# A change to a kernel

A Trainium2 kernel in Tile for eight cores. Each change is traced through the code before it is run; then its result is given, and at the end why.

## The inputs

From the reference program:

~~~python
kernel_name = 'mk_seq_postln_d1_jaxref_r4_da0119'
~~~

The reference program's inputs, by name, type and shape, before any split over the cores:

~~~text
L0_attn_x: bfloat16 [8, 512, 256]
L0_attn_sf_w: bfloat16 [256, 256]
L0_attn_sf_b: bfloat16 [256]
L0_attn_mask: bfloat16 [256, 256]
L0_attn_wq: bfloat16 [256, 256]
L0_attn_bq: bfloat16 [256]
L0_attn_wk: bfloat16 [256, 256]
L0_attn_bk: bfloat16 [256]
L0_attn_wv: bfloat16 [256, 256]
L0_attn_bv: bfloat16 [256]
L0_attn_wo: bfloat16 [256, 256]
L0_attn_bo: bfloat16 [256]
L0_attn_ff1_w: bfloat16 [1024, 256]
L0_attn_ff1_b: bfloat16 [1024]
L0_attn_ff2_w: bfloat16 [256, 1024]
L0_attn_ff2_b: bfloat16 [256]
L0_attn_g1: bfloat16 [256]
L0_attn_b1: bfloat16 [256]
L0_attn_g2: bfloat16 [256]
L0_attn_b2: bfloat16 [256]
L0_attn_g3: bfloat16 [256]
L0_attn_b3: bfloat16 [256]
L0_ffn_centroids: bfloat16 [8, 256]
L0_ffn_ln_g: bfloat16 [8, 256]
L0_ffn_ln_b: bfloat16 [8, 256]
L0_ffn_w1: bfloat16 [8, 1024, 256]
L0_ffn_b1: bfloat16 [8, 1024]
L0_ffn_w2: bfloat16 [8, 256, 1024]
L0_ffn_b2: bfloat16 [8, 256]
~~~

## The kernel

This version passes the check below. Parts that the changes do not touch are left out, as marked.

~~~python
import numpy as np
import concourse.bass as bass
from concourse import mybir
from concourse.libnrt import PhysicalAddress, get_dma_mask_from_physical, logical_to_physical_core_id
F32 = mybir.dt.float32
BF = mybir.dt.bfloat16
F16 = mybir.dt.float16
ALU = mybir.AluOpType
ACTF = mybir.ActivationFunctionType
AX = mybir.AxisListType
ALL = ("core_a", "core_b", "hbm")
GROUPS = [list(range(8))]
CAP = 128
SP = 256
def input_shard_spec():
    return {
        "L0_attn_x": (ALL, None, None),
        "L0_attn_ff1_w": (ALL, None),
        "L0_attn_ff2_w": (None, ALL),
        "L0_ffn_w1": (ALL, None, None),
        "L0_ffn_w2": (ALL, None, None),
        "L0_ffn_ln_g": (ALL, None),
        "L0_ffn_ln_b": (ALL, None),
        "L0_ffn_b1": (ALL, None),
    }
def kernel(tc, ins, outs):
    nc = tc.nc
    I = {k.replace("L0_attn_", "").replace("L0_ffn_", "e_"): v[:] for k, v in ins.items()}
    out = outs[0]
    with (
        tc.sbuf_pool(name="keep", bufs=1) as kp,
        tc.sbuf_pool(name="work", bufs=2) as wk,
        tc.psum_pool(name="ps", bufs=1) as ps,
        tc.manual_schedule(engines={mybir.EngineType.PE, mybir.EngineType.DVE, mybir.EngineType.Activation}),
    ):
        ring = [list(range(8)), 0]
        by_dve, by_act, no_one = [[0, 1, 2], 0], [[3, 4, 5, 6], 0], [[7], 0]
        def set_ring(ids):
            ring[0], ring[1] = ids, 0
        def bank(shape, dt, name, ring=ring):
            b = ring[0][ring[1] % len(ring[0])]
            ring[1] += 1
            return ps.tile(shape, dt, name=name, tag="b%d" % b)
        xb = kp.tile([128, 4, 256], BF, name="xb")
        xsrc = I["x"][0].rearrange("(t p) f -> p t f", p=128)
        def load_nat(name, eng):
            t = kp.tile([128, 2, 256], BF, name="n_" + name)
            eng.dma_start(out=t[:], in_=I[name].rearrange("(o p) i -> p o i", p=128))
            return t
        def load_vecs(tile_, names, eng):
            r0 = 0
            for n in names:
                src = I[n]
                src = src.rearrange("(r f) -> r f", f=128) if len(src.shape) == 1 else src.rearrange("e (r f) -> (e r) f", f=128)
                k = src.shape[0]
                eng.dma_start(out=tile_[r0:r0 + k, :], in_=src)
                r0 += k
        zrow = kp.tile([1, 512], BF, name="zrow")
        nc.gpsimd.memset(zrow[:], 0.0)
        ident = kp.tile([128, 128], BF, name="ident")
# ... lines 61 to 63 left out
        vr0 = kp.tile([4, 128], BF, name="vr0")
# ... lines 65 to 68 left out
        rowb = kp.tile([1, 2, 256], BF, name="rowb")
        nc.sync.dma_start(out=rowb[:, 0, :], in_=I["sf_b"].unsqueeze(0))
        row2 = kp.tile([2, 1, 256], BF, name="row2")
        sfw_n = load_nat("sf_w", nc.sync)
        msk_n = load_nat("mask", nc.sync)
        wq_n = load_nat("wq", nc.sync)
        wk_n = load_nat("wk", nc.sync)
        wv_n = load_nat("wv", nc.sync)
        eps_t = kp.tile([128, 1], F32, name="eps_t")
        nc.gpsimd.memset(eps_t[:], 1e-5)
        ones1 = kp.tile([2, 128], BF, name="ones1")
        nc.gpsimd.memset(ones1[:], 1.0)
        vrA = kp.tile([8, 128], BF, name="vrA")
        load_vecs(vrA, ["g2", "b2", "bq", "bk"], nc.gpsimd)
        ARR = np.zeros((128, 16), np.float32)
# ... lines 84 to 89 left out
        cst = kp.tile([128, 16], F32, name="cst")
        nc.gpsimd.dma_start(out=cst[:], in_=cst_d[:])
        vrB = kp.tile([30, 128], BF, name="vrB")
        load_vecs(vrB, ["e_ln_g", "e_ln_b", "sf_b", "bo", "ff2_b", "e_b1", "g3", "b3", "ff1_b"], nc.gpsimd)
        w1_n = kp.tile([128, 8, 256], BF, name="w1_n", tag="A")
        nc.sync.dma_start(out=w1_n[:], in_=I["e_w1"][0].rearrange("(c p) d -> p c d", p=128))
        w2_n = kp.tile([128, 2, 1024], BF, name="w2_n", tag="B")
        nc.sync.dma_start(out=w2_n[:], in_=I["e_w2"][0].rearrange("(o p) f -> p o f", p=128))
        cen_n = kp.tile([8, 256], BF, name="cen_n")
        nc.sync.dma_start(out=cen_n[:], in_=I["e_centroids"])
        ff1_n = kp.tile([128, 256], BF, name="ff1_n")
        nc.sync.dma_start(out=ff1_n[:], in_=I["ff1_w"])
        ff2_n = kp.tile([128, 2, 128], BF, name="ff2_n")
# ... lines 103 to 107 left out
        f2_bc = kp.tile([128, 256], BF, name="f2_bc")
        nc.sync.dma_start(out=f2_bc[:], in_=I["ff2_b"].unsqueeze(0).broadcast_to([128, 256]))
        eb2 = kp.tile([8, 256], BF, name="eb2")
        nc.sync.dma_start(out=eb2[:], in_=I["e_b2"])
        mean_w = kp.tile([128, 128], BF, name="mean_w")
        nc.gpsimd.memset(mean_w[:], 1.0 / 256)
        caus = kp.tile([128, 128], BF, name="caus")
# ... lines 115 to 117 left out
        va = kp.tile([128, 4, 16, 32], BF, name="va")
        nc.gpsimd.memset(va[:, :, :, 17:32], 0.0)
        nc.gpsimd.memset(va[:, :, :, 16:17], 1.0)
        act_copy, dve_copy = nc.scalar.copy, nc.vector.tensor_copy
        def warm(n, ring=ring):
            if n:
                junk = bank([128, 4, 128], F32, "junk", ring)
                for _ in range(n):
                    nc.tensor.matmul(junk[:], lhsT=ident[:], rhs=ident[:].unsqueeze(1).broadcast_to([128, 4, 128]),
                                     start=True, stop=True)
        def ln_bn(src_of):
            sts = []
            for i in range(2):
                st = wk.tile([128, 6], F32, name="st", bufs=4)
                nc.vector.bn_stats(out=st[:], in_=src_of(i))
                sts.append(st)
            return sts
        def ln_mv(sts, name):
            mv = wk.tile([128, 2, 2], F32, name="mv_" + name, bufs=2)
            for i in range(2):
                nc.vector.bn_aggr(out=mv[:, i, :], in_=sts[i][:])
            return mv
        def ln_stats(src_of, name):
            return ln_mv(ln_bn(src_of), name)
        def ln_sd(mv, name):
            sd = wk.tile([128, 2], F32, name="sd_" + name, bufs=2)
            nc.scalar.activation(out=sd[:], in_=mv[:, :, 1], func=ACTF.Sqrt, bias=eps_t[:], scale=1.0)
            return sd
        def ln_apply(src_of, mv, sd, name):
            rs = wk.tile([128, 2], F32, name="rs_" + name, bufs=2)
            nc.vector.reciprocal(out=rs[:], in_=sd[:])
            xhs = []
            for i in range(2):
                xh = wk.tile([128, 256], BF, name="xh", bufs=4)
                nc.vector.tensor_scalar(out=xh[:], in0=src_of(i), scalar1=mv[:, i, 0:1], scalar2=rs[:, i:i + 1],
                                        op0=ALU.subtract, op1=ALU.mult)
                xhs.append(xh)
            return xhs
        def ln_apply2(src_of, mv, sd, name):
            rs = wk.tile([128, 2], F32, name="rs_" + name, bufs=2)
            nc.vector.reciprocal(out=rs[:], in_=sd[:])
            nb = wk.tile([128, 1], F32, name="nb_" + name, bufs=2)
            xhs = [wk.tile([128, 256], BF, name="xh", bufs=4) for _ in range(2)]
            nc.vector.scalar_tensor_tensor(out=nb[:], in0=mv[:, 0, 0:1], scalar=-1.0, in1=rs[:, 0:1], op0=ALU.mult, op1=ALU.mult)
            nc.vector.tensor_scalar(out=xhs[1][:], in0=src_of(1), scalar1=mv[:, 1, 0:1], scalar2=rs[:, 1:2],
                                    op0=ALU.subtract, op1=ALU.mult)
            nc.scalar.activation(out=xhs[0][:], in_=src_of(0), func=ACTF.Identity, scale=rs[:, 0:1], bias=nb[:])
            return xhs
        def pair_T(xhs, dst, h, g, b, dve=True):
            trs = [bank([128, 256], BF, "tr") for _ in range(2)]
            for k in range(2):
# ... lines 169 to 171 left out
            def evac():
                for k in range(2):
                    d = dst[:, k, h * 256:(h + 1) * 256]
                    if k and dve:
                        nc.vector.tensor_scalar(out=d, in0=trs[k][:], scalar1=g(k), scalar2=b(k), op0=ALU.mult, op1=ALU.add)
                    else:
                        nc.scalar.activation(out=d, in_=trs[k][:], func=ACTF.Identity, scale=g(k), bias=b(k))
            return evac
        def weight_T(nat, ring=ring):
            tr = bank([128, 2, 256], BF, "trw", ring)
            for k in range(2):
                for o in range(2):
                    nc.tensor.transpose(out=tr[:, k, o * 128:(o + 1) * 128], in_=nat[:, o, k * 128:(k + 1) * 128],
                                        identity=ident[:])
            return tr
        def weight_out(tr, name, copy):
            wt = kp.tile([128, 2, 256], BF, name="t_" + name)
            copy(out=wt[:], in_=tr[:])
            return wt
        def vec_T(rows, n, ring=ring):
            tr = bank([128, n], BF, "trv", ring)
            nc.tensor.transpose(out=tr[:], in_=rows[:], identity=ident[0:n, 0:n])
            return tr
        def vec_out(tr, n, name):
            c = kp.tile([128, n], F32, name=name)
            nc.vector.tensor_copy(out=c[:], in_=tr[:])
            return c
        def bias_bank(brow, name, ring=ring):
            acc = bank([128, 2, 256], F32, name, ring)
            nc.tensor.matmul(acc[:], lhsT=ones1[0:1], rhs=rowb[:, brow:brow + 1, :].broadcast_to([1, 2, 256]),
                             start=True, stop=True)
            return acc
        def add_mm(dst, lhsT, rhs):
            nc.tensor.matmul(dst, lhsT=lhsT, rhs=rhs, start=False, stop=True, skip_group_check=True)
        lnT = kp.tile([128, 2, 512], BF, name="ln1T", tag="lnT_a")
        xp = lambda h: (lambda i: xb[:, 2 * h + i])
        accs1 = [ps.tile([128, 2, 256], F32, name="acc1", tag="b%d" % b) for b in (7, 6)]
        x1p = lambda h: (lambda i: accs1[h][:, i, :])
        set_ring([0, 1, 2, 3, 4, 5])
        for h in range(2):
            nc.tensor.matmul(accs1[h][:].rearrange("p t f -> p (t f)"), lhsT=zrow[:, 0:128], rhs=zrow[:], start=True, stop=True)
        for h in range(2):
            for i in range(2):
                add_mm(accs1[h][:, i, :], ident[:], xb[:, 2 * h + i, :])
        xbT = kp.tile([128, 2, 512], BF, name="xbT")
        trx = bank([128, 2, 512], BF, "trx")
        for t in range(4):
            for k in range(2):
                nc.tensor.transpose(out=trx[:, k, t * 128:(t + 1) * 128], in_=xb[:, t, k * 128:(k + 1) * 128], identity=ident[:])
        for k in range(2):
            act_copy(out=xbT[:, k, :], in_=trx[:, k, :])
        mv0 = ln_stats(xp(0), "a0")
        mv1 = ln_stats(xp(1), "a1")
        sd0, sd1 = ln_sd(mv0, "a0"), ln_sd(mv1, "a1")
        xh0 = ln_apply(xp(0), mv0, sd0, "a0")
        trv0 = vec_T(vr0, 4)
        for h in range(2):
            add_mm(accs1[h][:], ones1[0:1], rowb[:, 0:1, :].broadcast_to([1, 2, 256]))
        g1c, b1c = (lambda k: c0[:, k:k + 1]), (lambda k: c0[:, 2 + k:3 + k])
        ev0 = pair_T(xh0, lnT, 0, g1c, b1c, dve=False)
        c0 = vec_out(trv0, 4, "c0")
        W_n = kp.tile([128, 2, 256], BF, name="W_n")
        nc.vector.tensor_tensor(out=W_n[:], in0=sfw_n[:], in1=msk_n[:], op=ALU.mult)
        xh1 = ln_apply(xp(1), mv1, sd1, "a1")
        trs = weight_T(W_n)
        sfT = weight_out(trs, "sf", dve_copy)
        ev1 = pair_T(xh1, lnT, 1, g1c, b1c)
        ev0()
        ev1()
        def sf_mm(h, accs1=accs1):
            for i in range(2):
                t = 2 * h + i
                for k in range(2):
                    add_mm(accs1[h][:, i, :], lnT[:, k, t * 128:(t + 1) * 128], sfT[:, k, :])
# ... lines 246 to 250 left out
        trq = weight_T(wq_n)
        wqT = weight_out(trq, "wq", act_copy)
        xh0 = ln_apply(x1p(0), mv0, sd0, "b0")
        trA = vec_T(vrA, 8)
        trk = weight_T(wk_n)
        sd1 = ln_sd(mv1, "b1")
        wkT = weight_out(trk, "wk", act_copy)
        wvT = weight_out(weight_T(wv_n), "wv", act_copy)
        warm(2)
        cA = vec_out(trA, 8, "cA")
        xh1 = ln_apply(x1p(1), mv1, sd1, "b1")
        q4b = kp.tile([128, 2], F32, name="q4b")
        nc.vector.tensor_scalar(out=q4b[:], in0=cA[:, 4:6], scalar1=0.25, scalar2=None, op0=ALU.mult)
        kb1 = kp.tile([128, 2], F32, name="kb1")
        nc.vector.tensor_scalar(out=kb1[:], in0=cA[:, 6:8], scalar1=cst[:, 1:2], scalar2=None, op0=ALU.mult)
        ln2T = kp.tile([128, 2, 512], BF, name="ln2T", tag="lnT_b")
        g2c, b2c = (lambda k: cA[:, k:k + 1]), (lambda k: cA[:, 2 + k:3 + k])
        WL = 4096 + 16
        wp = kp.tile([128, WL], BF, name="wp", tag="D")
        w1t = kp.tile([128, 2, 1024], BF, name="w1t", tag="H")
        def w1_T(k, ring=ring):
            trb = bank([128, 1024], BF, "trb", ring)
            for c in range(8):
                nc.tensor.transpose(out=trb[:, c * 128:(c + 1) * 128], in_=w1_n[:, c, k * 128:(k + 1) * 128],
                                    identity=ident[:])
            return trb
        def w1_block(k, ring, copy):
            trb = w1_T(k, ring)
            copy(out=w1t[:, k, :], in_=trb[:])
        def w2_T(h, ring=ring):
            trb = bank([128, 1024], BF, "trb2", ring)
            for cc in range(4):
                for o in range(2):
                    c = 4 * h + cc
                    nc.tensor.transpose(out=trb[:, cc * 256 + o * 128:cc * 256 + (o + 1) * 128],
                                        in_=w2_n[:, o, c * 128:(c + 1) * 128], identity=ident[:])
            return trb
        def w2_block(h, ring, copy):
            trb = w2_T(h, ring)
            copy(out=wp[:, 2048 + h * 1024:2048 + (h + 1) * 1024], in_=trb[:])
        pair_T(xh0, ln2T, 0, g2c, b2c, dve=False)()
        ev1 = pair_T(xh1, ln2T, 1, g2c, b2c)
        set_ring([0, 1, 3])
# ... lines 294 to 296 left out
        ffp = kp.tile([128, 528], BF, name="ffp")
        def ff_block():
            trf = bank([128, 512], BF, "trf", by_dve)
            for k in range(2):
                nc.tensor.transpose(out=trf[:, k * 128:(k + 1) * 128], in_=ff1_n[:, k * 128:(k + 1) * 128], identity=ident[:])
            for o in range(2):
                nc.tensor.transpose(out=trf[:, 256 + o * 128:256 + (o + 1) * 128], in_=ff2_n[:, o, :], identity=ident[:])
            nc.vector.tensor_copy(out=ffp[:, 0:512], in_=trf[:])
        ct = kp.tile([128, 2, 8], BF, name="ct")
        cf = kp.tile([128, 2, 8], F32, name="cf")
        ch = kp.tile([128, 2, 16], BF, name="ch")
        ch2 = kp.tile([128, 2, 16], BF, name="ch2")
        cwf = kp.tile([128, 6, 8], F32, name="cwf")
        cw = kp.tile([128, 6, 16], BF, name="cw")
        def c_T():
            trc = bank([128, 2, 8], BF, "trcen", by_dve)
            for k in range(2):
                nc.tensor.transpose(out=trc[:, k, :], in_=cen_n[:, k * 128:(k + 1) * 128], identity=ident[0:8, 0:8])
            nc.vector.tensor_copy(out=ct[:], in_=trc[:])
        def c_center():
            pm = bank([128, 1, 8], F32, "pm", by_dve)
            for k in range(2):
                nc.tensor.matmul(pm[:, 0, :], lhsT=mean_w[:], rhs=ct[:, k, :], start=(k == 0), stop=(k == 1))
            nc.vector.tensor_tensor(out=cf[:], in0=ct[:], in1=pm[:].broadcast_to([128, 2, 8]), op=ALU.subtract)
            nc.gpsimd.tensor_copy(out=ch[:, :, 0:8], in_=cf[:])
            nc.gpsimd.tensor_tensor(out=ch[:, :, 8:16], in0=cf[:], in1=ch[:, :, 0:8], op=ALU.subtract)
            nc.gpsimd.tensor_scalar(out=ch2[:], in0=ch[:], scalar1=2.0, scalar2=None, op0=ALU.mult)
        def c_weights(lbc):
            pw = bank([128, 6, 16], F32, "pw", by_dve)
            nc.tensor.matmul(pw[:].rearrange("p a b -> p (a b)"), lhsT=zrow[:, 0:128], rhs=zrow[:, 0:96], start=True, stop=True)
            for o in range(2):
                add_mm(pw[:, 0, :], ff2_n[:, o, :], ch[:, o, :])
                for k in range(2):
                    add_mm(pw[:, 1 + k, :], W_n[:, o, k * 128:(k + 1) * 128], ch[:, o, :])
                    add_mm(pw[:, 3 + k, :], wo_n[:, o, k * 128:(k + 1) * 128], ch[:, o, :])
                for n in range(3):
                    add_mm(pw[0:1, 5, :], lbc[:, 2 + 2 * n + o:3 + 2 * n + o], ch[:, o, :])
            nc.vector.tensor_copy(out=cwf[:], in_=pw[:, :, 0:8])
            nc.vector.tensor_tensor(out=cwf[:], in0=cwf[:], in1=pw[:, :, 8:16], op=ALU.add)
            nc.gpsimd.tensor_copy(out=cw[:, :, 0:8], in_=cwf[:])
            nc.gpsimd.tensor_tensor(out=cw[:, :, 8:16], in0=cwf[:], in1=cw[:, :, 0:8], op=ALU.subtract)
            nc.gpsimd.tensor_copy(out=ffp[:, 512:528], in_=cw[:, 0, :])
        def w_vec():
            cB = vec_out(vec_T(vrB, 30, by_dve), 30, "cB")
            lbc = kp.tile([128, 8], BF, name="lbc")
            nc.vector.tensor_copy(out=lbc[:], in_=cB[:, 2:10])
            return cB, lbc
        def w_scale():
            for k in range(2):
                nc.gpsimd.tensor_scalar(out=wp[:, k * 1024:(k + 1) * 1024], in0=w1t[:, k, :], scalar1=cB[:, k:k + 1],
                                        scalar2=None, op0=ALU.mult)
        def w_bias(cB, lbc):
            pb1 = bank([128, 8], F32, "pb1", by_dve)
            for c in range(8):
                for k in range(2):
                    nc.tensor.matmul(pb1[:, c:c + 1], lhsT=w1t[:, k, c * 128:(c + 1) * 128], rhs=lbc[:, k:k + 1],
                                     start=(k == 0), stop=(k == 1))
            b1f = kp.tile([128, 8], F32, name="b1f")
            nc.vector.tensor_tensor(out=b1f[:], in0=pb1[:], in1=cB[:, 10:18], op=ALU.add)
            nc.vector.tensor_copy(out=wp[:, 4096:4104], in_=b1f[:])
            nc.vector.tensor_tensor(out=wp[:, 4104:4112], in0=b1f[:], in1=wp[:, 4096:4104], op=ALU.subtract)
        def w_send():
            ffa = kp.tile([128, 8, 528], BF, name="ffa")
            wa = kp.tile([128, 8, WL], BF, name="wa")
            with tc.collective(replica_groups=GROUPS, shared_outs=[ffa[:], wa[:]], sems=2) as cc:
                m0, m1 = cc.sems
                inc0 = cc.remote_dma_broadcast_einops(ffa[:], ffp[:], remote_sem=m0, repeat="R p f -> S p R f")
                inc1 = cc.remote_dma_broadcast_einops(wa[:], wp[:], remote_sem=m1, repeat="R p f -> S p R f")
                cc.wait_inc(m0, inc0, acquire=[ffa[:]])
                cc.wait_inc(m1, inc1, acquire=[wa[:]])
            return ffa, wa
        qT = kp.tile([128, 2, 512], BF, name="qT", tag="I")
        kTm = kp.tile([128, 2, 2, 512], BF, name="kTm", tag="F")
        def qk(o, which, ring=ring):
            pq = bank([128, 512], F32, "pq", ring)
            for k in range(2):
                nc.tensor.matmul(pq[:], lhsT=(wqT if which == "q" else wkT)[:, k, o * 128:(o + 1) * 128], rhs=ln2T[:, k, :],
                                 start=(k == 0), stop=(k == 1))
            if which == "q":
                nc.scalar.activation(out=qT[:, o, :], in_=pq[:], func=ACTF.Identity, scale=0.25, bias=q4b[:, o:o + 1])
            elif which == "k0":
                nc.vector.tensor_scalar(out=kTm[:, 0, o, :], in0=pq[:], scalar1=cA[:, 6 + o:7 + o], scalar2=cst[:, 0:1],
                                        op0=ALU.add, op1=ALU.mult)
            else:
                nc.scalar.activation(out=kTm[:, 1, o, :], in_=pq[:], func=ACTF.Identity, scale=cst[:, 1:2],
                                     bias=kb1[:, o:o + 1])
        def v_proj(hh, copy, ring):
            pv = bias_bank(1, "pv", ring)
            for i in range(2):
                t = 2 * hh + i
                for k in range(2):
                    add_mm(pv[:, i, :], ln2T[:, k, t * 128:(t + 1) * 128], wvT[:, k, :])
            copy(out=va[:, 2 * hh:2 * hh + 2, :, 0:16], in_=pv[:].rearrange("p t (h d) -> p t h d", d=16))
        ctxn = kp.tile([128, 4, 256], BF, name="ctxn")
        rounds, chunk_p = {}, {}
        def open_round(r):
            att = kp.tile([128, 4096], BF, name="att", tag="att%d" % (r % 2))
            rounds[r] = (att[:, 0:2048].rearrange("p (h k q) -> p h k q", h=4, k=4),
                         att[:, 2048:4096].rearrange("p (h q) -> p h q", h=4))
            if r % 2 == 0:
                chunk_p[r // 2] = kp.tile([128, 4, 2, 256], BF, name="attp", tag="attp%d" % (r // 2))
        def score_mm(c, par, dst, j, kc, q0):
            nc.tensor.matmul(dst, lhsT=kTm[32 * j:32 * j + 32, par, c, kc * 128:(kc + 1) * 128],
                             rhs=qT[32 * j:32 * j + 32, c, q0:q0 + dst.shape[1]], start=True, stop=True)
        def scores(r, dj, oj):
            aD, aO = rounds[r]
# ... lines 403 to 419 left out
        def scores_kc1(c, js):
            pt = {j: bank([128, 2, 256], F32, "sp", by_act) for j in js}
            for par in range(2):
                for j in js:
                    score_mm(c, par, pt[j][:, par, :], j, 1, 256)
            for j in js:
                nc.scalar.activation(out=chunk_p[c][:, j], in_=pt[j][:], func=ACTF.Relu)
        def av(r, qcs, cx, js=(0, 1, 2, 3)):
            aD, aO = rounds[r]
            c, par = r // 2, r % 2
            for j in js:
                h = 8 * c + 2 * j + par
                for qi, qc in enumerate(qcs):
                    for kc in range(qc + 1):
                        if kc == qc:
                            lhs = aD[:, j, kc, :]
                        elif kc == 0:
                            lhs = aO[:, j, (qc - 1) * 128:qc * 128]
                        elif kc == 2:
                            lhs = aO[:, j, 384:512]
                        else:
                            lhs = chunk_p[c][:, j, par, (qc - 2) * 128:(qc - 1) * 128]
                        nc.tensor.matmul(cx[:, qi, j, :], lhsT=lhs, rhs=va[:, kc, h, :], start=(kc == 0), stop=(kc == qc))
        def norm_steps(r, qcs, cx):
            c, par, n = r // 2, r % 2, len(qcs)
            rec = wk.tile([128, n, 4, 1], F32, name="rec%d" % n, bufs=2)
            nc.vector.tensor_scalar(out=rec[:], in0=cx[:, :, :, 16:17], scalar1=1e-9, scalar2=None, op0=ALU.add)
            yield
            nc.vector.reciprocal(out=rec[:], in_=rec[:])
            yield
            dst = ctxn[:, qcs[0]:qcs[0] + n, c * 128:(c + 1) * 128].rearrange("p t (j s d) -> p t j s d", s=2, d=16)
            nc.vector.tensor_tensor(out=dst[:, :, :, par, :], in0=cx[:, :, :, 0:16],
                                    in1=rec[:].broadcast_to([128, n, 4, 16]), op=ALU.mult)
            yield
        def norm(r, qcs, cx):
            for _ in norm_steps(r, qcs, cx):
                pass
        def cx_tile(b, n):
            return ps.tile([128, n, 4, 32], F32, name="cx", tag="b%d" % b)
        ctxT = kp.tile([128, 2, 512], BF, name="ctxT")
        def ctx_T(c, hh):
            tr = bank([128, 2, 128], BF, "trc", by_act)
            for i in range(2):
                nc.tensor.transpose(out=tr[:, i, :], in_=ctxn[:, 2 * hh + i, c * 128:(c + 1) * 128], identity=ident[:])
            nc.scalar.copy(out=ctxT[:, c, hh * 256:(hh + 1) * 256].rearrange("p (t q) -> p t q", t=2), in_=tr[:])
        pacc = {}
        def x2_start(t):
            pacc[t] = ps.tile([128, 256], F32, name="acc2", tag="b%d" % PB[t])
            nc.tensor.matmul(pacc[t][:], lhsT=ones1[0:2], rhs=row2[:, 0, :], start=True, stop=True)
            add_mm(pacc[t][:], ident[:], xb[:, t, :])
        def x2_sf(h):
            for t in (2 * h, 2 * h + 1):
                for k in range(2):
                    add_mm(pacc[t][:], lnT[:, k, t * 128:(t + 1) * 128], sfT[:, k, :])
        def x2_wo(h):
            for t in (2 * h, 2 * h + 1):
                for c in range(2):
                    add_mm(pacc[t][:], ctxT[:, c, t * 128:(t + 1) * 128], woT[:, c, :])
        ALLQ = (0, 1, 2, 3)
# ... lines 479 to 483 left out
        open_round(0)
        scores(0, lo, hi)
        v_proj(0, act_copy, by_act)
        scores(0, hi, lo)
        scores_kc1(0, lo)
        v_proj(1, dve_copy, by_dve)
        for r in range(1, 4):
            open_round(r)
            scores(r, lo, hi)
            if r % 2:
                scores_kc1(r // 2, hi)
            cx = cx_tile(7, 4)
            av(r - 1, ALLQ, cx, lo)
            if r == 1:
                c_T()
                qk(1, "q", by_act)
            if r == 2:
                ff_block()
                w2_block(0, by_act, act_copy)
            if r == 3:
                PB = [by_act[0][(by_act[1] + i) % 4] for i in range(2)] + [0, 7]
                warm(1, [PB[0:1], 0])
            scores(r, hi, lo)
            if r == 1:
                c_center()
                qk(1, "k0", by_dve)
            if r == 2:
                w_bias(cB, lbc)
            av(r - 1, ALLQ, cx, hi)
            if r % 2 == 0:
                scores_kc1(r // 2, lo)
            norm(r - 1, ALLQ, cx)
            if r == 1:
                qk(1, "k1", by_act)
                w1_block(1, by_dve, dve_copy)
                cB, lbc = w_vec()
                c_weights(lbc)
                w_scale()
            if r == 2:
                w2_block(1, by_dve, dve_copy)
                ffa, wa = w_send()
            if r == 3:
                rest = [i for i in by_act[0] if i not in PB]
                by_act[0], by_act[1] = rest, 0
                ctx_T(0, 0)
                ctx_T(0, 1)
                x2_start(0)
        cxa, cxb = cx_tile(1, 2), cx_tile(2, 2)
        av(3, lo, cxa)
        woT = weight_out(weight_T(wo_n, by_act), "wo", act_copy)
        av(3, hi, cxb)
        x2_start(1)
        na, nb = norm_steps(3, lo, cxa), norm_steps(3, hi, cxb)
        for _ in na:
# ... lines 538 to 548 left out
        x0b = kp.tile([128, 4, 256], F32, name="x0b")
        for t in range(4):
            nc.gpsimd.tensor_tensor(out=x0b[:, t], in0=xb[:, t], in1=f2_bc[:], op=ALU.add)
        triu = kp.tile([128, 128], BF, name="triu")
# ... lines 553 to 555 left out
        onesb = kp.tile([128, 128], BF, name="onesb")
        nc.gpsimd.memset(onesb[:], 1.0)
        onesh = kp.tile([128, 128], F16, name="onesh")
        nc.gpsimd.memset(onesh[:], 1.0)
        identf = kp.tile([128, 128], F32, name="identf")
        nc.gpsimd.tensor_copy(out=identf[:], in_=ident[:])
        iotah = kp.tile([128, 8, CAP], F16, name="iotah")
        nc.gpsimd.iota(iotah[:], pattern=[[SP, 8], [1, CAP]], base=0, channel_multiplier=0,
                       allow_small_or_imprecise_dtypes=True)
        ecst = kp.tile([128, 4, 8], F32, name="ecst")
        nc.gpsimd.iota(ecst[:], pattern=[[0, 4], [SP, 8]], base=0, channel_multiplier=0,
                       allow_small_or_imprecise_dtypes=True)
        rev8 = kp.tile([128, 4, 8], F32, name="rev8")
        nc.gpsimd.iota(rev8[:], pattern=[[0, 4], [-1, 8]], base=8, channel_multiplier=0,
                       allow_small_or_imprecise_dtypes=True)
        x0f = kp.tile([128, 4, 272], F32, name="x0f")
        x2p = lambda h: (lambda i: pacc[2 * h + i][:])
        ln3T = kp.tile([128, 2, 512], BF, name="ln3T", tag="lnT_a")
        def x0_add(t):
            nc.vector.tensor_tensor(out=x0f[:, t, 0:256], in0=pacc[t][:], in1=x0b[:, t], op=ALU.add)
# ... lines 576 to 582 left out
        def c_init():
            nc.tensor.matmul(pa[:], lhsT=ones1[0:1], rhs=cw[0:1, 5:6, :].broadcast_to([1, 4, 16]), start=True, stop=True)
            for t in range(4):
                tok = slice(t * 128, (t + 1) * 128)
                for k in range(2):
                    add_mm(pa[:, t, :], xbT[:, k, tok], ch2[:, k, :])
                    add_mm(pa[:, t, :], lnT[:, k, tok], cw[:, 1 + k, :])
                    add_mm(pa[:, t, :], ctxT[:, k, tok], cw[:, 3 + k, :])
        set_ring([1, 2] + rest + [1, 2] + PB[0:1])
        c_init()
        hT = kp.tile([128, 8, 512], BF, name="hT", tag="E")
        phs = {}
        def ff1_mm(h, cp):
            ph = phs[h, cp] = bank([128, 2, 256], F32, "ph")
            for ci in range(2):
                c = 2 * cp + ci
                for k in range(2):
                    nc.tensor.matmul(ph[:, ci, :], lhsT=ffa[:, c, k * 128:(k + 1) * 128],
                                     rhs=ln3T[:, k, h * 256:(h + 1) * 256], start=(k == 0), stop=(k == 1))
        def ff1_out(h, cp):
            for ci in range(2):
                c = 2 * cp + ci
                dst = hT[:, c, h * 256:(h + 1) * 256]
                if cp % 2 == 0:
                    nc.scalar.activation(out=dst, in_=phs[h, cp][:, ci, :], func=ACTF.Relu, bias=f1b(c))
                else:
                    nc.vector.tensor_scalar(out=dst, in0=phs[h, cp][:, ci, :], scalar1=f1b(c),
                                            scalar2=0.0, op0=ALU.add, op1=ALU.max)
        def ff1(h, cps):
            for cp in cps:
                ff1_mm(h, cp)
                ff1_out(h, cp)
        u = kp.tile([128, 4, 272], F32, name="u", tag="C")
        x2x = kp.tile([128, 4, 256], F32, name="x2x", tag="A")
        xg = kp.tile([128, 4, 256], BF, name="xg", tag="I")
        acc3 = {}
        def ff2_mm(t, cs):
            if cs[0] == 0:
                acc3[t] = bank([128, 272], F32, "acc3")
            for c in cs:
                nc.tensor.matmul(acc3[t][:], lhsT=hT[:, c, t * 128:(t + 1) * 128], rhs=ffa[:, c, 256:528],
                                 start=(c == 0), stop=(c == 7))
        def ff2_out(t):
            nc.vector.tensor_tensor(out=u[:, t], in0=acc3[t][:], in1=x0f[:, t], op=ALU.add)
        def ff2(t):
            ff2_mm(t, range(8))
            ff2_out(t)
        r1 = kp.tile([128, 4], F32, name="r1")
        rr4 = kp.tile([128, 4], F32, name="rr4")
        nb4 = kp.tile([128, 4], F32, name="nb4")
        post = {}
        post_mv = [kp.tile([128, 2, 2], F32, name="post_mv%d" % h) for h in range(2)]
        def post_st(t):
            st = wk.tile([128, 6], F32, name="st", bufs=4)
            nc.vector.bn_stats(out=st[:], in_=u[:, t, 0:256])
            nc.vector.bn_aggr(out=post_mv[t // 2][:, t % 2, :], in_=st[:])
        def post_a(h):
            post[h] = post_mv[h], ln_sd(post_mv[h], "post%d" % h)
        def post_b(h):
            mv, sd = post[h]
            r = r1[:, 2 * h:2 * h + 2]
            nc.vector.reciprocal(out=r, in_=sd[:])
            vv = wk.tile([128, 2], F32, name="vv", bufs=2)
            nc.vector.tensor_tensor(out=vv[:], in0=r, in1=mv[:, :, 1], op=ALU.mult)
            r2 = wk.tile([128, 2], F32, name="r2", bufs=2)
            nc.vector.tensor_scalar(out=r2[:], in0=r, scalar1=2.0, scalar2=None, op0=ALU.mult)
            nc.vector.tensor_tensor(out=vv[:], in0=vv[:], in1=r, op=ALU.mult)
            sd2 = wk.tile([128, 2], F32, name="sd2", bufs=2)
            nc.scalar.activation(out=sd2[:], in_=vv[:], func=ACTF.Sqrt, bias=eps_t[:], scale=1.0)
            for i in range(2):
                t = 2 * h + i
                nc.gpsimd.tensor_scalar(out=x2x[:, t], in0=u[:, t, 0:256], scalar1=mv[:, i, 0:1], scalar2=r2[:, i:i + 1],
                                        op0=ALU.subtract, op1=ALU.mult)
            post[h] = mv, sd2
        def post_c(h):
            mv, sd2 = post[h]
            rr = rr4[:, 2 * h:2 * h + 2]
            nc.vector.reciprocal(out=rr, in_=sd2[:])
            yield
            nc.vector.tensor_tensor(out=rr, in0=rr, in1=r1[:, 2 * h:2 * h + 2], op=ALU.mult)
            yield
            nc.vector.scalar_tensor_tensor(out=nb4[:, 2 * h:2 * h + 2], in0=mv[:, :, 0], scalar=-1.0, in1=rr, op0=ALU.mult,
                                           op1=ALU.mult)
            yield
        def post_d(t, act):
            if act:
                nc.scalar.activation(out=xg[:, t], in_=u[:, t, 0:256], func=ACTF.Identity, scale=rr4[:, t:t + 1],
                                     bias=nb4[:, t:t + 1])
            else:
                nc.vector.tensor_scalar(out=xg[:, t], in0=u[:, t, 0:256], scalar1=post_mv[t // 2][:, t % 2, 0:1],
                                        scalar2=rr4[:, t:t + 1], op0=ALU.subtract, op1=ALU.mult)
        pair_T(xh0, ln3T, 0, g3c, b3c)()
        warm(3, [[rest[0]], 0])
# ... lines 676 to 681 left out
        x0_add(1)
        ff1_mm(0, 1)
        pair_T(xh1, ln3T, 1, g3c, b3c)()
        ff1_out(0, 1)
        set_ring(PB[0:2] + rest + [0, 1, 2])
        ff1(0, (2,))
        x0_add(2)
        x0_add(3)
        ff1(0, (3,))
        ff1(1, (0, 1))
        ff1(1, (2, 3))
        ff2(0)
        post_st(0)
        ff2(1)
        post_st(1)
        post_a(0)
        ff2(2)
        post_b(0)
        post_st(2)
        ff2(3)
        warm(4, no_one)
        pc0, pc1 = post_c(0), post_c(1)
        next(pc0)
        aff = kp.tile([128, 4, 8], F32, name="aff")
        nc.vector.tensor_tensor(out=aff[:], in0=u[:, :, 256:264], in1=u[:, :, 264:272], op=ALU.add)
        next(pc0)
        amax = kp.tile([128, 4, 1], F32, name="amax")
        nc.vector.reduce_max(out=amax[:], in_=aff[:], axis=AX.X)
        next(pc0)
        post_st(3)
        post_a(1)
        eq = kp.tile([128, 4, 8], F32, name="eq")
        nc.vector.tensor_tensor(out=eq[:], in0=aff[:], in1=amax[:].broadcast_to([128, 4, 8]), op=ALU.is_equal)
        post_d(0, True)
        nc.vector.tensor_tensor(out=eq[:], in0=eq[:], in1=rev8[:], op=ALU.mult)
        post_b(1)
        first = kp.tile([128, 4, 1], F32, name="first")
        nc.vector.reduce_max(out=first[:], in_=eq[:], axis=AX.X)
        oneh = kp.tile([128, 4, 8], BF, name="oneh")
        nc.vector.tensor_tensor(out=oneh[:], in0=rev8[:], in1=first[:].broadcast_to([128, 4, 8]), op=ALU.is_equal)
        pcum = ps.tile([128, 5, 8], F32, name="pcum", tag="b6")
        nc.tensor.matmul(pcum[:, 0:4], lhsT=triu[:], rhs=oneh[:], start=True, stop=False)
        for t in range(3):
            m = 3 - t
            nc.tensor.matmul(pcum[:, t + 1:4, :], lhsT=onesb[:], rhs=oneh[:, t:t + 1, :].broadcast_to([128, m, 8]),
                             start=False, stop=(t == 2))
        for t in range(4):
            nc.tensor.matmul(pcum[:, 4, :], lhsT=onesb[:], rhs=oneh[:, t, :], start=(t == 0), stop=(t == 3))
        next(pc1)
        next(pc1)
        next(pc1)
        post_d(1, False)
        post_d(2, True)
        post_d(3, True)
        warm(4)
        posn = kp.tile([128, 4, 8], F32, name="posn")
        slot = kp.tile([128, 4, 1], F32, name="slot")
        P = kp.tile([128, 4, 8, CAP], BF, name="P", tag="D")
        def to_slots(rank):
            nc.vector.scalar_tensor_tensor(out=posn[:], in0=rank, scalar=float(SP - 1), in1=ecst[:], op0=ALU.min, op1=ALU.add)
            nc.vector.tensor_tensor(out=posn[:], in0=posn[:], in1=oneh[:], op=ALU.mult)
            nc.vector.reduce_sum(out=slot[:], in_=posn[:], axis=AX.X)
        def one_hots(h):
            for t in range(4):
                nc.vector.tensor_scalar(out=P[:, t, 4 * h:4 * h + 4], in0=iotah[:, 4 * h:4 * h + 4],
                                        scalar1=slot[:, t, :], scalar2=None, op0=ALU.is_equal)
        dgs = {}
        def slot_diag():
            for t in range(4):
                dgs[t] = wk.tile([128, 128], F16, name="dg", bufs=4)
                nc.vector.tensor_scalar(out=dgs[t][:], in0=ident[:], scalar1=slot[:, t, :], scalar2=None, op0=ALU.mult)
        to_slots(pcum[:, 0:4])
        one_hots(0)
        ranks = kp.tile([128, 4, 8], F32, name="ranks")
        over = kp.tile([1, 1], mybir.dt.int32, name="over")
        most = kp.tile([1, 1], F32, name="most")
        nc.vector.reduce_max(out=most[:], in_=pcum[0:1, 4, :], axis=AX.X)
        nc.vector.tensor_scalar(out=over[:], in0=most[:], scalar1=float(CAP), scalar2=None, op0=ALU.is_gt)
        one_hots(1)
        slot_diag()
        nc.vector.tensor_copy(out=ranks[:], in_=pcum[:, 0:4])
        alin = kp.tile([128, 4], F32, name="alin")
        nc.gpsimd.tensor_tensor(out=alin[:], in0=amax[:].rearrange("p t o -> p (t o)"), in1=r1[:], op=ALU.mult)
        alpha = kp.tile([128, 4], F32, name="alpha")
        nc.scalar.activation(out=alpha[:], in_=alin[:], func=ACTF.Sigmoid)
        nc.scalar.preload_act_table(ACTF.Sqrt)
        ohT = kp.tile([8, 512], BF, name="ohT")
        set_ring([0, 1, 2, 3, 4, 5])
        accs = [ps.tile([128, 2, 256], F32, name="facc", tag="b%d" % i) for i in (6, 7)]
        xsT = kp.tile([128, 2, 8, CAP], BF, name="xsT", tag="F")
        def gather(h):
            pg = [bank([128, 4, CAP], F32, "pg") for _ in range(2)]
            for t in range(4):
                for k in range(2):
                    nc.tensor.matmul(pg[k][:], lhsT=xg[:, t, k * 128:(k + 1) * 128], rhs=P[:, t, 4 * h:4 * h + 4],
                                     start=(t == 0), stop=(t == 3))
            for k in range(2):
                (dve_copy if k else act_copy)(out=xsT[:, k, 4 * h:4 * h + 4], in_=pg[k][:])
        b1a = kp.tile([128, 8, 8], F32, name="b1a")
        nc.gpsimd.tensor_tensor(out=b1a[:], in0=wa[:, :, 4096:4104], in1=wa[:, :, 4104:4112], op=ALU.add)
        PT = kp.tile([128, 8, 512], BF, name="PT", tag="E")
        Y = kp.tile([128, 8, 256], BF, name="Y", tag="G")
        sb = kp.tile([128, 512], F16, name="sb")
        def slot_rows():
            psb = bank([128, 512], F32, "psb")
            for t in range(4):
                nc.tensor.matmul(psb[:, t * 128:(t + 1) * 128], lhsT=onesh[:], rhs=dgs[t][:], start=True, stop=True)
            nc.scalar.copy(out=sb[:], in_=psb[:])
        def combine_init():
            for i in range(2):
                nc.tensor.matmul(accs[i][:].rearrange("p t f -> p (t f)"), lhsT=zrow[:, 0:128], rhs=zrow[:], start=True, stop=True)
                for j in range(2):
                    t = 2 * i + j
                    nc.tensor.matmul(accs[i][:, j, :], lhsT=ohT[:, t * 128:(t + 1) * 128], rhs=eb2[:], start=False, stop=True,
                                     skip_group_check=True)
        gather(0)
        spill = nc.values_load(over[0:1, 0:1], min_val=0, max_val=1)
# ... lines 799 to 805 left out
        def mm1(e):
            ht = wk.tile([128, 8, CAP], BF, name="ht", bufs=3)
# ... lines 808 to 823 left out
        def mm2(e):
            py = bank([128, 256], F32, "py")
            for c in range(8):
                nc.tensor.matmul(py[:], lhsT=hts[e][:, c, :], rhs=wa[:, e, 2048 + c * 256:2048 + (c + 1) * 256],
                                 start=(c == 0), stop=(c == 7))
            nc.scalar.copy(out=Y[:, e, :], in_=py[:])
            nc.vector.tensor_scalar(out=PT[:, e, :], in0=sb[:], scalar1=cst[:, 2 + e:3 + e], scalar2=None,
                                    op0=ALU.is_equal)
        def comb(e):
            for t in range(4):
                nc.tensor.matmul(accs[t // 2][:, t % 2, :], lhsT=PT[:, e, t * 128:(t + 1) * 128], rhs=Y[:, e, :],
                                 start=False, stop=True, skip_group_check=True)
        mm1(0)
        mm1(1)
# ... lines 838 to 846 left out
        with tc.If(spill > 0, preferred_fallthrough_block=False):
            for _ in range(3):
                low = kp.tile([128, 4, 8], F32, name="low")
                nc.vector.tensor_scalar(out=ranks[:], in0=ranks[:], scalar1=float(-CAP), scalar2=None, op0=ALU.add)
                nc.vector.tensor_scalar(out=low[:], in0=ranks[:], scalar1=0.0, scalar2=1024.0, op0=ALU.is_lt, op1=ALU.mult)
                nc.vector.tensor_tensor(out=low[:], in0=low[:], in1=ranks[:], op=ALU.add)
                to_slots(low[:])
                one_hots(0)
                one_hots(1)
# ... lines 856 to 863 left out
        ob = kp.tile([128, 4, 256], BF, name="ob", tag="H")
        og = [kp.tile([128, 2, 8, 256], BF, name="og", tag="att%d" % i) for i in range(2)]
        fin = {}
        def fin_a(t):
            z = wk.tile([128, 256], F32, name="z", bufs=3)
            nc.vector.scalar_tensor_tensor(out=z[:], in0=accs[t // 2][:, t % 2, :], scalar=alpha[:, t:t + 1], in1=x2x[:, t],
                                           op0=ALU.mult, op1=ALU.add)
            st = wk.tile([128, 6], F32, name="st", bufs=4)
            nc.vector.bn_stats(out=st[:], in_=z[:])
            mv = wk.tile([128, 2], F32, name="mvf", bufs=4)
            nc.vector.bn_aggr(out=mv[:], in_=st[:])
            sd = wk.tile([128, 1], F32, name="sdf", bufs=4)
            nc.scalar.activation(out=sd[:], in_=mv[:, 1:2], func=ACTF.Sqrt, bias=eps_t[:], scale=1.0)
            fin[t] = z, mv, sd
        def fin_b(t):
            z, mv, sd = fin[t]
            rs = wk.tile([128, 1], F32, name="rsf", bufs=4)
            nc.vector.reciprocal(out=rs[:], in_=sd[:])
            nc.vector.tensor_scalar(out=ob[:, t], in0=z[:], scalar1=mv[:, 0:1], scalar2=rs[:],
                                    op0=ALU.subtract, op1=ALU.mult)
        fin_a(0)
        for t in range(1, 4):
# ... lines 886 to 888 left out
        dst = out.rearrange("r (t p) f -> t p r f", p=128)
        n_eng = None
        with tc.collective(replica_groups=GROUPS, shared_outs=[og[0][:], og[1][:]], sems=4) as cc:
            for arm in tc.SwitchCoreId([mybir.EngineType.Pool, mybir.EngineType.SP], n=256):
                rank = arm.logical % 8
                here = lambda r: logical_to_physical_core_id(arm.logical - rank + r, arm.node_id_4, trn_type="TRN2")
                if rank == 0:
                    cc.wait_entry_barrier(synchronizes=[og[0][:], og[1][:]])
                    for t in range(4):
# ... lines 898 to 901 left out
                else:
                    to = PhysicalAddress.from_phys(here(0), node_id=arm.node_id_4)
                    for t in range(4):
                        cc.remote_dma(og[t // 2][:, t % 2, rank], ob[:, t], remote_sem=cc.sems[t], pid=to.pnc,
                                      routing_id=to.rid, dma_engine_mask=get_dma_mask_from_physical(here(rank), here(0)))
~~~

## The check

Each version is built for the chip and then run in the instruction-level simulator with its race detector on. The run must end, and the outputs must be finite and agree with the reference within bounds. A version can fail by a data race, a semaphore race, a deadlock, NaN or inf, wrong values, a read of memory that it has not written, or a refusal by the build. The simulator fills memory that was never written with NaN and refuses most reads of bytes that still belong to an earlier tile. Tile gives a tile its slot at its first write; tiles of one tag take their slots in the order in which the code first writes them, while other ready work may be reordered; a deadlock over slots is found when the kernel is built.

## Change 1, to the kernel above

~~~diff
--- before.py
+++ after.py
@@ -218,11 +218,11 @@
         for t in range(4):
             for k in range(2):
                 nc.tensor.transpose(out=trx[:, k, t * 128:(t + 1) * 128], in_=xb[:, t, k * 128:(k + 1) * 128], identity=ident[:])
-        for k in range(2):
-            act_copy(out=xbT[:, k, :], in_=trx[:, k, :])
         mv0 = ln_stats(xp(0), "a0")
         mv1 = ln_stats(xp(1), "a1")
         sd0, sd1 = ln_sd(mv0, "a0"), ln_sd(mv1, "a1")
+        for k in range(2):
+            act_copy(out=xbT[:, k, :], in_=trx[:, k, :])
         xh0 = ln_apply(xp(0), mv0, sd0, "a0")
         trv0 = vec_T(vr0, 4)
         for h in range(2):
@@ -331,11 +331,18 @@
                     add_mm(pw[:, 3 + k, :], wo_n[:, o, k * 128:(k + 1) * 128], ch[:, o, :])
                 for n in range(3):
                     add_mm(pw[0:1, 5, :], lbc[:, 2 + 2 * n + o:3 + 2 * n + o], ch[:, o, :])
+            return pw
+        def c_weights_out(pw):
             nc.vector.tensor_copy(out=cwf[:], in_=pw[:, :, 0:8])
+            yield
             nc.vector.tensor_tensor(out=cwf[:], in0=cwf[:], in1=pw[:, :, 8:16], op=ALU.add)
-            nc.gpsimd.tensor_copy(out=cw[:, :, 0:8], in_=cwf[:])
-            nc.gpsimd.tensor_tensor(out=cw[:, :, 8:16], in0=cwf[:], in1=cw[:, :, 0:8], op=ALU.subtract)
-            nc.gpsimd.tensor_copy(out=ffp[:, 512:528], in_=cw[:, 0, :])
+            yield
+            nc.vector.tensor_copy(out=cw[:, :, 0:8], in_=cwf[:])
+            yield
+            nc.vector.tensor_tensor(out=cw[:, :, 8:16], in0=cwf[:], in1=cw[:, :, 0:8], op=ALU.subtract)
+            nc.vector.tensor_copy(out=ffp[:, 512:520], in_=cw[:, 0, 0:8])
+            nc.vector.tensor_tensor(out=ffp[:, 520:528], in0=cwf[:, 0, :], in1=cw[:, 0, 0:8], op=ALU.subtract)
+            yield
         def w_vec():
             cB = vec_out(vec_T(vrB, 30, by_dve), 30, "cB")
             lbc = kp.tile([128, 8], BF, name="lbc")
@@ -498,7 +505,10 @@
                 c_T()
                 qk(1, "q", by_act)
             if r == 2:
+                pw = c_weights(lbc)
                 ff_block()
+                cwo = c_weights_out(pw)
+                next(cwo)
                 w2_block(0, by_act, act_copy)
             if r == 3:
                 PB = [by_act[0][(by_act[1] + i) % 4] for i in range(2)] + [0, 7]
@@ -508,7 +518,10 @@
                 c_center()
                 qk(1, "k0", by_dve)
             if r == 2:
+                next(cwo)
                 w_bias(cB, lbc)
+                next(cwo)
+                next(cwo)
             av(r - 1, ALLQ, cx, hi)
             if r % 2 == 0:
                 scores_kc1(r // 2, lo)
@@ -517,7 +530,6 @@
                 qk(1, "k1", by_act)
                 w1_block(1, by_dve, dve_copy)
                 cB, lbc = w_vec()
-                c_weights(lbc)
                 w_scale()
             if r == 2:
                 w2_block(1, by_dve, dve_copy)
@@ -632,20 +644,27 @@
         nb4 = kp.tile([128, 4], F32, name="nb4")
         post = {}
         post_mv = [kp.tile([128, 2, 2], F32, name="post_mv%d" % h) for h in range(2)]
+        post_bn = {}
+        def post_s(t):
+            post_bn[t] = wk.tile([128, 6], F32, name="st", bufs=4)
+            nc.vector.bn_stats(out=post_bn[t][:], in_=u[:, t, 0:256])
+        def post_t(t):
+            nc.vector.bn_aggr(out=post_mv[t // 2][:, t % 2, :], in_=post_bn[t][:])
         def post_st(t):
-            st = wk.tile([128, 6], F32, name="st", bufs=4)
-            nc.vector.bn_stats(out=st[:], in_=u[:, t, 0:256])
-            nc.vector.bn_aggr(out=post_mv[t // 2][:, t % 2, :], in_=st[:])
+            post_s(t)
+            post_t(t)
         def post_a(h):
             post[h] = post_mv[h], ln_sd(post_mv[h], "post%d" % h)
         def post_b(h):
             mv, sd = post[h]
             r = r1[:, 2 * h:2 * h + 2]
             nc.vector.reciprocal(out=r, in_=sd[:])
+            yield
             vv = wk.tile([128, 2], F32, name="vv", bufs=2)
             nc.vector.tensor_tensor(out=vv[:], in0=r, in1=mv[:, :, 1], op=ALU.mult)
             r2 = wk.tile([128, 2], F32, name="r2", bufs=2)
             nc.vector.tensor_scalar(out=r2[:], in0=r, scalar1=2.0, scalar2=None, op0=ALU.mult)
+            yield
             nc.vector.tensor_tensor(out=vv[:], in0=vv[:], in1=r, op=ALU.mult)
             sd2 = wk.tile([128, 2], F32, name="sd2", bufs=2)
             nc.scalar.activation(out=sd2[:], in_=vv[:], func=ACTF.Sqrt, bias=eps_t[:], scale=1.0)
@@ -654,6 +673,7 @@
                 nc.gpsimd.tensor_scalar(out=x2x[:, t], in0=u[:, t, 0:256], scalar1=mv[:, i, 0:1], scalar2=r2[:, i:i + 1],
                                         op0=ALU.subtract, op1=ALU.mult)
             post[h] = mv, sd2
+            yield
         def post_c(h):
             mv, sd2 = post[h]
             rr = rr4[:, 2 * h:2 * h + 2]
@@ -696,29 +716,37 @@
         post_st(1)
         post_a(0)
         ff2(2)
-        post_b(0)
-        post_st(2)
+        pb0 = post_b(0)
+        next(pb0)
+        post_s(2)
+        next(pb0)
+        next(pb0)
         ff2(3)
         warm(4, no_one)
-        pc0, pc1 = post_c(0), post_c(1)
-        next(pc0)
+        pc0, pc1, pb1 = post_c(0), post_c(1), post_b(1)
+        post_t(2)
         aff = kp.tile([128, 4, 8], F32, name="aff")
         nc.vector.tensor_tensor(out=aff[:], in0=u[:, :, 256:264], in1=u[:, :, 264:272], op=ALU.add)
         next(pc0)
         amax = kp.tile([128, 4, 1], F32, name="amax")
         nc.vector.reduce_max(out=amax[:], in_=aff[:], axis=AX.X)
         next(pc0)
-        post_st(3)
-        post_a(1)
+        post_s(3)
         eq = kp.tile([128, 4, 8], F32, name="eq")
         nc.vector.tensor_tensor(out=eq[:], in0=aff[:], in1=amax[:].broadcast_to([128, 4, 8]), op=ALU.is_equal)
+        next(pc0)
         post_d(0, True)
+        post_t(3)
+        post_a(1)
         nc.vector.tensor_tensor(out=eq[:], in0=eq[:], in1=rev8[:], op=ALU.mult)
-        post_b(1)
         first = kp.tile([128, 4, 1], F32, name="first")
         nc.vector.reduce_max(out=first[:], in_=eq[:], axis=AX.X)
+        post_d(1, True)
         oneh = kp.tile([128, 4, 8], BF, name="oneh")
         nc.vector.tensor_tensor(out=oneh[:], in0=rev8[:], in1=first[:].broadcast_to([128, 4, 8]), op=ALU.is_equal)
+        next(pb1)
+        next(pb1)
+        next(pb1)
         pcum = ps.tile([128, 5, 8], F32, name="pcum", tag="b6")
         nc.tensor.matmul(pcum[:, 0:4], lhsT=triu[:], rhs=oneh[:], start=True, stop=False)
         for t in range(3):
@@ -727,20 +755,17 @@
                              start=False, stop=(t == 2))
         for t in range(4):
             nc.tensor.matmul(pcum[:, 4, :], lhsT=onesb[:], rhs=oneh[:, t, :], start=(t == 0), stop=(t == 3))
-        next(pc1)
-        next(pc1)
-        next(pc1)
-        post_d(1, False)
-        post_d(2, True)
-        post_d(3, True)
         warm(4)
         posn = kp.tile([128, 4, 8], F32, name="posn")
         slot = kp.tile([128, 4, 1], F32, name="slot")
         P = kp.tile([128, 4, 8, CAP], BF, name="P", tag="D")
-        def to_slots(rank):
+        def to_slots(rank, between=iter(())):
             nc.vector.scalar_tensor_tensor(out=posn[:], in0=rank, scalar=float(SP - 1), in1=ecst[:], op0=ALU.min, op1=ALU.add)
             nc.vector.tensor_tensor(out=posn[:], in0=posn[:], in1=oneh[:], op=ALU.mult)
+            next(between, None)
             nc.vector.reduce_sum(out=slot[:], in_=posn[:], axis=AX.X)
+            next(between, None)
+            next(between, None)
         def one_hots(h):
             for t in range(4):
                 nc.vector.tensor_scalar(out=P[:, t, 4 * h:4 * h + 4], in0=iotah[:, 4 * h:4 * h + 4],
@@ -750,7 +775,9 @@
             for t in range(4):
                 dgs[t] = wk.tile([128, 128], F16, name="dg", bufs=4)
                 nc.vector.tensor_scalar(out=dgs[t][:], in0=ident[:], scalar1=slot[:, t, :], scalar2=None, op0=ALU.mult)
-        to_slots(pcum[:, 0:4])
+        to_slots(pcum[:, 0:4], pc1)
+        post_d(2, True)
+        post_d(3, True)
         one_hots(0)
         ranks = kp.tile([128, 4, 8], F32, name="ranks")
         over = kp.tile([1, 1], mybir.dt.int32, name="over")
~~~

### Trace

1. Hunks, in the diff's order.
 - (a) The `xbT` copies move behind `ln_sd` on ACT; they touch `trx` and `xbT`.
 - (b) `c_weights` returns `pw`. `c_weights_out` becomes a generator with four yields, and its `cw` and `ffp` writes move from GpSimd to DVE.
 - (c) In r == 2, `pw = c_weights(lbc)` and `next(cwo)` surround `ff_block`; this touches the `by_dve` ring (tags b0, b1, b2).
 - (d) In r == 2, after `scores(r, hi, lo)`, there is one `next(cwo)`, then `w_bias`, then two more.
 - (e) `c_weights(lbc)` leaves r == 1.
 - (f) `post_st` splits into `post_s` and `post_t`, and `post_b` becomes a generator with three yields.
 - (g) The tail is reordered: `pb0`, `pb1`, `pc0`, `pc1`, and `post_d(1, True)` on ACT.
 - (h) `to_slots` takes `between`; `post_d(2)` and `post_d(3)` move behind it.

2. Hunk (a). Does anything read `xbT` or need `trx`'s bank before the copies? `trx` is the first draw of `set_ring([0, 1, 2, 3, 4, 5])`, so it sits in bank 0. The next draws are `trv0` (1), `ev0`'s two `tr` (2, 3), `trs` (4) and `ev1`'s two (5, 0). The draw that returns to bank 0 is in `pair_T(xh1, ...)`, written after the copies. ACT runs the two Sqrts first, and besides `eps_t` they need only `mv0` and `mv1`, which come from `xb` on DVE. `xbT` is first read in `c_init`. Closed.

3. Hunk (b), contents. Step one writes `cwf` from `pw[:, :, 0:8]`; step two adds `pw[:, :, 8:16]`; step three writes `cw[:, :, 0:8]`; step four writes `cw[:, :, 8:16]`, `ffp[:, 512:520]` and `ffp[:, 520:528]`. The low half is `cwf[:, 0, :]` minus `cw[:, 0, 0:8]`, the same value the old copy of `cw[:, 0, :]` carried. `pw` is one PSUM input beside an SBUF `cwf`, which respects the limit of one PSUM tensor input for VectorE. Four `next(cwo)` calls exist, one in (c) and three in (d), so all four steps run before `w_send()` broadcasts `ffp`. Values are sound.

4. Hunks (c) and (e), names. `lbc` comes from `w_vec()` at the end of r == 1, and `ch` from `c_center()` in r == 1. Both precede r == 2, and `cw` is first read in `c_init`. Closed for names.

5. Hunks (c) and (d), banks. How long does `pw` hold its bank, and who draws from `by_dve` meanwhile? `pw` is read by step one, before `w2_block(0, ...)`, and by step two, which is written only after `scores(r, hi, lo)`. The old code did both reads immediately after the matmuls.
 Draws in r == 2 from `pw` on: `pw` takes ring position X, and `trf` takes X+1. `w2_block(0, by_act, ...)` draws elsewhere. Then comes `scores(2, hi, lo)`. `by_dve` has three banks, so X+3 is `pw`'s bank again.

6. How many `by_dve` banks does `scores` draw? Lines 403 to 419 are left out, so the count is partly inferred. `hi` has two members: `cx_tile(2, 2)` makes n = 2, and `norm_steps(3, hi, cxb)` takes `len(qcs)` as n against it. Per j, `aD[:, j]` has 4 x 128 = 512 columns and `aO[:, j]` has 384 + 128 = 512. In fp32 that is 2048 bytes, one whole bank per j. The Trainium skill states in its PSUM page that TensorE writes fp32 on this chip except for transposes, and that one matmul output stays in one bank. So the `dj` part needs two banks and the `oj` part two.
 The code around PB supports a split by engine. `PB` names the next two `by_act` banks just before `scores(3, hi, lo)`, as if that call takes exactly two from `by_act`. The remaining two would then come from `by_dve`, whose ring is named for DVE evacuation.

7. Real numbers, leaving any draw on lines 294 to 296 as an offset. Draws before `pw` in the printed text: `pv` 1, scores of r = 0 four, scores of r = 1 four, `trcen`, `pm`, `qk k0`, `trb` and `trv` five, scores(2, lo, hi) two; total 16. So `pw` is draw 16, bank 1. `trf` is draw 17, bank 2. scores(2, hi, lo) draws 18 (bank 0) and 19 (bank 1). Bank 1 is still `pw`. An offset renames banks but leaves the distance of three.

8. Does the second diagonal tile's matmul get the slot? The pool is `ps` with `bufs=1`, one slot per tag. The slot passes on when all accessors of `pw` are done, and its last accessor is the DVE add `in1=pw[:, :, 8:16]`. That add comes from the second `next(cwo)`, behind `scores(r, hi, lo)` in DVE order. `tc.manual_schedule(engines={PE, DVE, Activation})` keeps these queues as written. The DVE evacuations of draws 18 and 19 belong to `scores` and so precede the add.
 The cycle is: the matmul into draw 19 waits for `pw`'s release; the release waits for the add; the add stands behind the evacuation of draw 19 in DVE's queue; that evacuation waits for the matmul. Nothing breaks it, since `next(cwo)` in (c) performs only the first read.

9. Was the old code free of this? There `pw` was followed at once by both DVE reads, and `trcen`, `pm`, `trf` and `pb1` are read directly after being filled. In the new code `pw` alone of the `by_dve` tiles is held across a `scores` call. Had `scores` drawn only one `by_dve` bank, draw 19 would be `pb1`, after the add, and no cycle would exist.

10. Hunks (f) and (g). `next(pb0)` three times completes `post[0] = mv, sd2` before `next(pc0)`. `pc0` advances three times before `post_d(0, True)`, so `rr4` and `nb4` for t = 0, 1 exist, covering `post_d(1, True)`. `post_s(3)` and `post_t(3)` precede `post_a(1)`, which precedes `next(pb1)`. `post_t(2)` precedes `post_a(1)` too. The four `st` buffers suffice, since at most two are pending.

11. Hunk (h). `pc1` starts inside `to_slots`, after `pb1`'s third step. Its three nexts write `rr4` and `nb4` for t = 2, 3 before `post_d(2, True)`. In the spill branch the default `iter(())` is exhausted and `next(between, None)` does nothing. `xg` is complete before `gather(0)`. Closed.

12. Weighing. Values, names and the tail hold. The fault expected first is the slot cycle on `pw`'s bank, found while the schedule is built. It rests on `scores` drawing two `by_dve` banks per call, which is inferred from shapes, ring names and the PB line. The forecast is a deadlock; the remaining doubt is the unseen body of `scores`.

Verdict before the run: it deadlocks (chance of passing: 20 in 100).

### Result

The version deadlocked.

~~~text
concourse.bass_interp.DeadlockException: Deadlock detected!
Tile sd_663 (needed by I-667, InstMatmult from kernel.py::406) is waiting for a slot of tag 'b1' of pool 'ps' (bufs=1); all of that tag's slots are held by pw_627.
If the tiles on a line above must be live at the same time, raise bufs= for their tag or give some of them another tag.
Core 0, ins I-668, InstMatmult from kernel.py::406 deadlocked waiting for instruction I-667, InstMatmult from kernel.py::406 to start in instruction I-668
Core 0, ins I-669, InstMatmult from kernel.py::406 deadlocked waiting for instruction I-668, InstMatmult from kernel.py::406 to start in instruction I-669
Core 0, ins I-673, InstMatmult from kernel.py::406 deadlocked waiting for instruction I-671, InstMatmult from kernels/tile_own_6
~~~

## Trying a fix

Step 8 found this fault: `sd_663` is the `scores` tile that it calls draw 19, refused tag `b1` because `pw_627` awaits its second DVE read. The line at fault is the `next(cwo)` before `w_bias`; that read has to precede `scores(r, hi, lo)`.

~~~diff
--- before.py
+++ after.py
@@ -511,4 +511,5 @@
                 next(cwo)
                 w2_block(0, by_act, act_copy)
+                next(cwo)
             if r == 3:
                 PB = [by_act[0][(by_act[1] + i) % 4] for i in range(2)] + [0, 7]
@@ -519,5 +520,4 @@
                 qk(1, "k0", by_dve)
             if r == 2:
-                next(cwo)
                 w_bias(cB, lbc)
                 next(cwo)
~~~

Both DVE reads of `pw` now stand before `scores(r, hi, lo)`, so bank 1 can be released when that call returns to it. The later steps read only `cwf` and `cw` in SBUF. Four `next(cwo)` calls remain, all before `w_send()`, and no draw is added. The tail of the change has not been reached by the run, but its dependencies hold in the printed order; the left-out lines leave a modest doubt. Chance of passing: 90 in 100.

The patched version passed the check.

The pass confirms that with the second read of `pw` ahead of `scores(r, hi, lo)` the slot wait is gone; the patched version was not run on a chip. The patch cures the fault for the check. It gives up only the placing of one DVE add after `scores`; the later two steps stay behind `w_bias`. The tail's hunks passed with the rest, so none is proven alone. The forecast leaves room for the left-out lines.

## Why change 1 failed

The rule comes from the code: with `bufs=1` a tag's next tile waits for the last use of the tile that holds the slot, and `manual_schedule` keeps PE and DVE as written. A last read placed behind work that waits for that next tile closes a cycle. Before the change both DVE reads followed the matmuls into `pw` at once, ahead of any later `by_dve` draw, and that protected these lines.

On a chip. The build stops while the instructions are being ordered, so no program exists and nothing reaches a chip.

The trace in hindsight. Step 8 decided it, after the distance of three in steps 5 and 7.

Steps 6 to 8 rested on the left-out body of `scores`: two `by_dve` draws per call were inferred from shapes, ring names and the `PB` line. The result settles that a draw of `scores` reaches `pw`'s bank. The DVE half of the cycle, an evacuation inside that body, is still inferred, since those lines are left out; the patched version, which moves only that read, bears it out. Step 4 is false where it says that `cw` is first read in `c_init`: the fourth step of `c_weights_out` reads `cw[:, :, 0:8]` in r == 2, after the third has written it, so the verdict does not turn on it. It also keeps the reordered tail that steps 10 and 11 closed, and no second fault showed.

To carry over. When a change splits a PSUM tile's readers into later steps, count the ring draws between its first write and its last read, callees included. With one slot per tag and engines kept in written order, a draw that returns to that bank before the last read closes a cycle if that read stands behind work that waits for the drawn tile.
